# A change to a kernel

A Trainium2 kernel in raw Bass. Each change is traced through the code before it is run; then its result is given, and at the end why.

## The inputs

From the reference program:

~~~python
kernel_name = 'mk_xattn_ffn_d2_seqx_r8_f5d6c7'
~~~

The reference program's inputs, by name, type and shape:

~~~text
x: float32 [16, 100, 256]
ctx_512: float32 [16, 1444, 64]
L0_xattn_Wq: float32 [2048, 256]
L0_xattn_w_kc_q: float32 [16, 128, 192]
L0_xattn_w_kc_kv: float32 [16, 128, 64]
L0_xattn_W_qr: float32 [16, 192, 64]
L0_xattn_W_kr: float32 [16, 64, 64]
L0_xattn_Wo: float32 [256, 2048]
L0_ffn_router_w: float32 [8, 256]
L0_ffn_Wg: float32 [8, 688, 256]
L0_ffn_Wu: float32 [8, 688, 256]
L0_ffn_Wd: float32 [8, 256, 688]
L1_xattn_Wq: float32 [256, 256]
L1_xattn_Wkv_expand: float32 [512, 64]
L1_xattn_Wout: float32 [256, 256]
L1_ffn_gate_w: float32 [16, 256]
L1_ffn_w1: float32 [16, 256, 176]
L1_ffn_w2: float32 [16, 176, 256]
L1_ffn_sw1: float32 [1, 256, 176]
L1_ffn_sw2: float32 [1, 176, 256]
~~~

## The kernel

This version passes the check below. Parts that the changes do not touch are left out, as marked.

~~~python
from contextlib import ExitStack
import concourse.bass as bass
from concourse import mybir
ALU = mybir.AluOpType
ACT = mybir.ActivationFunctionType
F32 = mybir.dt.float32
F32R = mybir.dt.float32r
BF16 = mybir.dt.bfloat16
U32 = mybir.dt.uint32
AX = mybir.AxisListType
P = 128
B, S, D = 16, 100, 256
SK, DC = 1444, 64
# ... lines 14 to 18 left out
NC = B // CB
# ... lines 20 to 27 left out
TOK1 = P
# ... lines 29 to 31 left out
class Core:
    def __init__(self, nc, ctx):
        self.nc, self.ctx = nc, ctx
        self.banks = ctx.enter_context(nc.psum_tensor("banks", [P, 8, PSUM_COLS], F32))
        self.psum = [self.banks[:, i, :] for i in range(8)]
        self.stats = fixed(ctx, nc, "stats", [S, B, 6])
        self.sems = []
    def batch_stats(self, X, b):
        return self.nc.vector.bn_stats(self.stats[:, b, :], X[:, b, :])
    def sem(self, name):
        self.sems.append(self.nc.alloc_semaphore(name=name))
        return self.sems[-1]
# ... lines 44 to 47 left out
def fixed(ctx, nc, name, shape, dtype=F32):
    return ctx.enter_context(nc.sbuf_tensor(name, shape, dtype))
def as_f32(ap):
    return ap.bitcast(F32)
def layernorm(core, tag, X, XN, ident, XH, XL, known=0, loads=None, first=None, arrive=None, ident_in=None):
    nc, psum = core.nc, core.psum
    ring = XN.shape[1]
    with ExitStack() as ctx:
# ... lines 56 to 63 left out
        with nc.Block() as block:
# ... lines 65 to 69 left out
            def _(v):
# ... lines 71 to 77 left out
                def chained(ins):
                    nonlocal step
                    step += 1
                    ins.then_inc(dve, 1)
# ... lines 82 to 89 left out
                nc.vector.scalar_tensor_tensor(var, diff, 0.25, sq, ALU.mult, ALU.add).then_inc(var_ready, 1)
# ... lines 91 to 97 left out
                for b in range(B):
                    if b >= ring and b % CB == 0:
                        v.wait_ge(turned, ((b - ring) // CB + 1) * KD)
                    nc.vector.tensor_scalar(XN[:, b % ring, :], X[:, b, :], small[:, 0, b:b + 1], small[:, 3, b:b + 1],
                                            ALU.subtract, ALU.mult).then_inc(xn_ready, 1)
# ... lines 103 to 130 left out
def split_products(nc, out, parts, first=True, last=True):
# ... lines 132 to 134 left out
    for n, (lhs, rhs) in enumerate(todo):
        ins = nc.tensor.matmul(out, lhs, rhs, start=first and n == 0, stop=last and n == len(todo) - 1)
    return ins
class FoldInputs:
    def __init__(self, core, dram, arena):
        self.dram = dram
        at = 0
        def view(parts, inner):
            nonlocal at
            at += H * inner
            return arena[0:parts, at - H * inner:at].rearrange("p (h i) -> p h i", h=H)
        self.wq, self.wkq, self.wqr = view(K0, D), view(K0, DQ), view(R0, DQ)
        self.wkr, self.wo, self.wkv = view(R0, DC), view(K0, D), view(K0, DC)
        self.in_q = core.sem("fw_in_q")
        self.in_r = core.sem("fw_in_r")
        self.in_o = core.sem("fw_in_o")
    def load(self, sp):
        dram = self.dram
# ... lines 153 to 155 left out
        dram = self.dram
# ... lines 157 to 161 left out
    nc, psum = core.nc, core.psum
# ... lines 163 to 214 left out
class LatentKeys:
# ... lines 216 to 218 left out
    def __init__(self, core, ctx, dram, arena):
        nc = core.nc
        self.core, self.dram = core, dram
        at = 0
        def view(cols):
            nonlocal at
            at += cols
            return arena[:, at - cols:at]
        self.QS, self.QB = ([fixed(ctx, nc, name, [P, self.QW], F32R)] for name in ("QS0", "QB0"))
        self.KH, self.KB = ([fixed(ctx, nc, name, [P, SKP], F32R)] for name in ("KH0", "KB0"))
        self.KV = [view(KT * DC).rearrange("p (t c) -> p t c", t=KT)]
        self.raw, self.ropeT = (view(2 * SK).rearrange("p (r s) -> p r s", r=2) for _ in range(2))
        self.rawk, self.prodk = (view(KT * DC).rearrange("p (t c) -> p t c", t=KT) for _ in range(2))
        self.ropek = view(2 * KT * DC).rearrange("p (r t c) -> p r t c", r=2, t=KT)
        self.rest = arena[:, at:]
        self.prod = view(8 * CH)[0:HALF].rearrange("p (u n c) -> p u n c", u=2, n=4)
        self.rot = view(8 * CH)[0:HALF].rearrange("p (u n c) -> p u n c", u=4, n=2)
        self.consts = core.sem("at_consts")
        self.rows_set = core.sem("at_rowsset")
        self.pads = core.sem("at_pads")
        self.q_in = [core.sem(f"at_q{r}") for r in range(self.BUFS)]
        self.kv_in = core.sem("at_kvin")
        self.rot_step = core.sem("at_rotstep")
        self.kh_ready = core.sem("at_kh")
        self.k_ready = core.sem("at_k")
# ... lines 244 to 292 left out
    def rotate_part(self, eng, ops, b, i):
# ... lines 294 to 300 left out
        if i < 4:
            row = i // 2
            ins = ops.tensor_tensor(raw[:, row, half], raw[:, row, half], ropeT[:, row, half], ALU.mult)
        elif i < 6:
            a, z = (i - 4) * DC // 2, (5 - i) * DC // 2
            ins = ops.tensor_tensor(prodk[:, :, a:a + DC // 2], rawk[:, :, z:z + DC // 2],
                                    ropek[:, 1, :, a:a + DC // 2], ALU.mult)
        elif i == 6:
            parts_done(6)
            ins = ops.tensor_tensor(rawk, rawk, ropek[:, 0], ALU.mult)
        elif i < 9:
            half = slice((i - 7) * KR, (i - 6) * KR)
            parts_done(4)
            ins = ops.tensor_tensor(raw[:, 0, half], raw[:, 0, half], raw[:, 1, half], ALU.add)
        elif i == 9:
            parts_done(7)
            ins = ops.tensor_tensor(self.KV[r], rawk, prodk, ALU.add)
        else:
# ... lines 319 to 321 left out
            ins = ops.tensor_tensor(self.KB[r][DC:, half], raw[DC:, 0, half], as_f32(self.KH[r][DC:, half]), ALU.subtract)
        ins.then_inc(self.k_ready if i == self.ROT else self.rot_step, 1)
# ... lines 324 to 327 left out
def latent_queries(core, dram, XH, XL, AH, AL, M2, queries, normed, keys):
    nc, psum = core.nc, core.psum
    SLOTS, BUFS, TURNS = 2, 2, 4
    HP = H // 2
    with ExitStack() as ctx:
# ... lines 333 to 338 left out
        cleared = core.sem("lq_cleared")
# ... lines 340 to 348 left out
        with nc.Block() as block:
            @block.sync
            def _(sp):
                sp.dma_start(rope[:], dram["rope_q"]).then_inc(rope_in, 16)
                sp.wait_ge(zeros_set, 1)
                for rows in normed:
                    sp.dma_start(rows.rearrange("(b p) d -> p b d", p=Dispatch.PITCH)[S:],
                                 zeros[:].to_broadcast([Dispatch.PITCH - S, B, D])).then_inc(cleared, 16)
# ... lines 357 to 374 left out
                sp.wait_ge(cleared, 32)
# ... lines 376 to 450 left out
def latent_attention(core, X, ident, queries, recips, BB, keys):
    nc, psum, banks = core.nc, core.psum, core.banks
# ... lines 453 to 469 left out
    with ExitStack() as ctx:
        keys.more_buffers(ctx)
        QS, QB, KH, KB, KV = keys.QS, keys.QB, keys.KH, keys.KB, keys.KV
        R = fixed(ctx, nc, "R", [P, EB, 2, CH])
        EA = fixed(ctx, nc, "EA", [P, CH])
        ES = keys.rest[:, 12 * CH:16 * CH].rearrange("p (g o c) -> p g o c", g=2, o=2)
# ... lines 476 to 487 left out
        rows_in = core.sem("at_rowsin")
# ... lines 489 to 548 left out
        def max_pair(pe, b, i):
# ... lines 550 to 557 left out
            for f in pieces(i):
                t, j = divmod(f, KC)
                rows = slice((f % 2) * DC, (f % 2 + 1) * DC)
# ... lines 561 to 564 left out
        def turn_max(pe, b):
            pe.wait_ge(nm_ready, b_val(b) + 1)
            nc.tensor.transpose(psum[F0][0:QT, 0:P], NM[:, :], ident[:, :]).then_inc(turned, 1)
# ... lines 568 to 587 left out
        def sum_even(v, b, n):
# ... lines 589 to 592 left out
            if t == 0:
                ins = nc.vector.tensor_copy(acc, tile_of(n, 0))
            elif t < KT - 1:
                ins = nc.vector.tensor_tensor(acc, acc, tile_of(n, 0), ALU.add)
            else:
                if b is not FIRST:
                    v.wait_ge(sum_done, b_val(b) * 2 + (p - 1))
                ins = nc.vector.tensor_tensor(ES[:, p, 0, :], acc, tile_of(n, 0), ALU.add)
            ins.then_inc(even_sum, 1)
        def sum_odd(pool, b, n):
# ... lines 603 to 613 left out
            nc.gpsimd.tensor_tensor(out, first, tile_of(n, 1), ALU.add).then_inc(odd_sum, 1)
# ... lines 615 to 634 left out
        def divide(eng, ops, b):
# ... lines 636 to 638 left out
            ops.tensor_tensor(CT.rearrange("p h s -> p (h s)"), CU[b_mod(b)].rearrange("p g c -> p (g c)"),
                                    RS.rearrange("p h s -> p (h s)"), ALU.mult).then_inc(ct_ready, 1)
# ... lines 641 to 645 left out
        def add_output(v, b):
            v.wait_ge(out_ready, b_val(b) + 2)
            x = X[:, b_val(b), :]
            nc.vector.tensor_tensor(x, psum[F0 + 1][0:S, 0:D], x, ALU.add).then_inc(res_done, 1)
        class Batch:
            def __init__(self, turn, r):
                self.turn, self.r = turn + r // BUFS, r % BUFS
# ... lines 653 to 666 left out
        with nc.Block() as block:
            @block.sync
            def _(sp):
# ... lines 670 to 672 left out
                for r in range(1, BUFS):
                    sp.dma_start(as_f32(QB[r][0:DC, :]), as_f32(QB[0][0:DC, :])).then_inc(rows_in, 16)
                    sp.dma_start(as_f32(KB[r][0:DC, :]), as_f32(KB[0][0:DC, :])).then_inc(rows_in, 16)
                sp.wait_ge(rows_in, 64)
# ... lines 677 to 743 left out
            def _(pe):
# ... lines 745 to 772 left out
                def step(b, has_next, has_keys):
                    for m in range(NS // 2):
                        if has_next and m == 0:
                            if b is FIRST:
                                pe.wait_ge(pads, keys.PADS_FIRST + BUFS - 1)
                                pe.wait_ge(rows_in, 64)
# ... lines 779 to 851 left out
class Chain:
    def __init__(self, eng, sem):
        self.eng, self.sem, self.done = eng, sem, 0
    def apart(self, ins):
        self.done += 1
        ins.then_inc(self.sem, 1)
# ... lines 858 to 862 left out
class Dispatch:
    G = 4
    USED = 48
    PITCH = 128
    def __init__(self, core, keep, stage, dram, tag, X, ident, E, tok, grouped, normed, buffers=None):
        nc = core.nc
        self.core, self.dram, self.tag, self.X, self.ident, self.E = core, dram, tag, X, ident, E
        self.tok, self.tiles, self.grouped, self.normed = tok, most_tiles(E, tok), grouped, normed
        self.full = -(-B * S // tok)
        self.pieces = self.tiles * tok // P
        G, full, tiles, pieces = self.G, self.full, self.tiles, self.pieces
        self.w = fixed(keep, nc, tag + "w", [S, 4, B])
        self.slots = fixed(keep, nc, tag + "slots", [S, 2 * B], U32)
# ... lines 876 to 892 left out
        self.flat = fixed(stage, nc, tag + "flat", [E, B * S])
# ... lines 894 to 901 left out
        self.both = fixed(stage, nc, tag + "both", [S, B + 1, E], BF16)
# ... lines 903 to 905 left out
        self.before = fixed(stage, nc, tag + "before", [S, E, E])
# ... lines 907 to 909 left out
        self.slf = fixed(stage, nc, tag + "slf", [S, 2 * B])
# ... lines 911 to 933 left out
        self.flat_ready = core.sem(tag + "flat")
# ... lines 935 to 954 left out
    def store_rows(self, sp):
        sp.wait_ge(self.xn_ready, B)
        sp.dma_start(self.normed.rearrange("(b p) d -> p b d", p=self.PITCH)[0:S], self.XN[:]).then_inc(self.rows_stored, 16)
    def gpsimd(self, pool):
        iota = self.core.nc.gpsimd.iota
        iota(self.steps[:], [[self.tok, self.full]], base=0, channel_multiplier=0, allow_small_or_imprecise_dtypes=True).then_inc(self.numbered, 1)
# ... lines 961 to 969 left out
        nc, psum, E = self.core.nc, self.core.psum, self.E
# ... lines 971 to 1026 left out
        nc, psum = self.core.nc, self.core.psum
# ... lines 1028 to 1047 left out
    def vector(self, v):
        nc, psum, vec = self.core.nc, self.core.psum, self.core.nc.vector
        E, G, tiles, pieces, grouped, X, XN, w = self.E, self.G, self.tiles, self.pieces, self.grouped, self.X, self.XN, self.w
# ... lines 1051 to 1061 left out
        vec.scalar_tensor_tensor(var, diff, 0.25, sq, ALU.mult, ALU.add).then_inc(self.var_ready, 1)
# ... lines 1063 to 1073 left out
        for b in range(B):
            vec.tensor_scalar(XN[:, b, :], X[:, b, :], small[:, 0, b:b + 1], small[:, 3, b:b + 1],
                              ALU.subtract, ALU.mult).then_inc(self.xn_ready, 1)
# ... lines 1077 to 1120 left out
        vec.tensor_tensor(self.both[:, 0:B, :], one[:], two[:], ALU.add).then_inc(self.chosen, 1)
        if not grouped:
            vec.tensor_tensor(w[:, 0, :], top[:, :, 1], top[:, :, 0], ALU.subtract).then_inc(self.asked, 1)
        over, used, start, before, past, tef = self.over, self.used, self.start, self.before, self.past, self.tef
# ... lines 1125 to 1154 left out
        vec.tensor_tensor(self.KM[:], self.K[:], self.token[:].rearrange("p (m o) -> p m o", o=1).to_broadcast([S, 2 * B, pieces]),
                          ALU.mult).then_inc(self.k_known, 1)
        vec.tensor_scalar(self.KS[:], self.K[:], self.mine[:], None, ALU.mult).then_inc(self.k_known, 1)
# ... lines 1158 to 1180 left out
class GatedWeights:
# ... lines 1182 to 1184 left out
    def __init__(self, core, ctx, dram):
        nc = core.nc
        self.dram = dram
        self.up = fixed(ctx, nc, "m0_up", [P, E0, KD, self.NU, self.TR * self.NT])
        self.stage_d = [fixed(ctx, nc, f"m0_stage_d{u}", [self.TR, self.NT, D]) for u in range(self.BUFS)]
        self.landed = [core.sem(f"m0_landed{e}") for e in range(E0)]
        self.known = core.sem("m0_known")
        self.down_in = [core.sem(f"m0_down_in{u}") for u in range(self.BUFS)]
        flat = self.up[:].rearrange("p e k n i -> p (e k n i)")
        per_expert = KD * self.NU * self.TR * self.NT
        at = E0 * per_expert
        def place(parts, cols):
            nonlocal at
            at -= cols
            assert at >= self.EARLY * per_expert
            return flat[0:parts, at:at + cols]
        self.rows = place(S, B * D).rearrange("p (b d) -> p b d", b=B)
        self.places = place(S, B * P).bitcast(BF16).rearrange("p (m i) -> p m i", m=2 * B)
        self.back = flat[0:S, 0:B * 2 * D].rearrange("p (b n d) -> p b n d", b=B, n=2)
# ... lines 1204 to 1209 left out
    def load_down(self, sp, tile_expert, k):
        e = bass.ds(sp.value_load(tile_expert[0:1, k:k + 1], min_val=0, max_val=E0 - 1), 1)
        u = k % self.BUFS
        for rows in (slice(0, self.SPLIT_AT), slice(self.SPLIT_AT, self.TR)):
            sp.dma_start(self.stage_d[u][rows].rearrange("p t d -> p (t d)"),
                         self.dram["m0_down"][e, rows].rearrange("o p t d -> p (o t d)")).then_inc(self.down_in[u], 16)
class GatedRows:
    BUFS = 3
    def __init__(self, core, ctx):
        nc = core.nc
        self.xg = fixed(ctx, nc, "e0_xg", [P, self.BUFS, D])
        self.x_in = [core.sem(f"e0_x_in{u}") for u in range(self.BUFS)]
    def gather(self, pool, d, k):
        pool.indirect_dma_start(self.xg[:, k % self.BUFS, :], None, d.normed[:, :],
                                bass.IndirectOffsetOnAxis(d.source[:, k:k + 1], 0)).then_inc(self.x_in[k % self.BUFS], 16)
def gated_moe(core, dram, X, ident, normed, results, causal):
    nc = core.nc
    KEYS_FIRST = 5
    with ExitStack() as ctx:
        weights = GatedWeights(core, ctx, dram)
        rows = GatedRows(core, ctx)
# ... lines 1231 to 1271 left out
        gated_experts(core, X, ident, d, weights, rows, results, causal, latents)
def gated_experts(core, X, ident, d, weights, rows, results, causal, latents):
    nc, psum = core.nc, core.psum
    BUFS, NU, TR, NT, tiles = weights.BUFS, weights.NU, weights.TR, weights.NT, d.tiles
    tag, U, PARTS = "e0_", 2, 2
    PT, PC = NT // PARTS, TR * NT // PARTS
    UB, TB, XB, YB = 0, NU * PARTS, NU * PARTS + PARTS, NU * PARTS + PARTS + 1
    assert YB < 8
    with ExitStack() as ctx:
        UW, known, back = weights.up, weights.known, weights.back
        stage_d, down_in = weights.stage_d, weights.down_in
        UH, UL = (fixed(ctx, nc, tag + name, [P, KD, NU, TR * NT], F32R) for name in ("UH", "UL"))
        xg, x_in, XBUFS = rows.xg, rows.x_in, rows.BUFS
# ... lines 1285 to 1287 left out
        G = fixed(ctx, nc, tag + "G", [TOK0, PC])
# ... lines 1289 to 1303 left out
        back_in = [core.sem(f"{tag}back{b}") for b in range(B)]
        first_in = core.sem(tag + "first_in")
        added = core.sem(tag + "added")
        def part_of(c):
            return slice(c * PC, (c + 1) * PC)
        def expert_of(eng, k):
            return eng.value_load(d.tile_expert[0:1, k:k + 1], min_val=0, max_val=E0 - 1)
        def whole_part(e, i):
            return UW[:, bass.ds(e, 1), i % KD, :, part_of(i // KD)].rearrange("p o n i -> p (o n) i")
# ... lines 1313 to 1315 left out
        with nc.Block() as block:
            @block.sync
            def _(sp):
                for k in range(1, BUFS):
                    weights.load_down(sp, d.tile_expert, k)
                for e in range(weights.EARLY, E0):
                    weights.load_up(sp, e)
                for e in range(weights.EARLY, E0):
                    weights.announce(sp, e)
                for k in range(BUFS, tiles):
                    sp.wait_ge(down_done, (k - BUFS + 1) * PARTS)
                    weights.load_down(sp, d.tile_expert, k)
                    if k == 2 * BUFS:
                        causal.load(sp)
                for u, s in enumerate(stored):
                    sp.wait_ge(s, 16 * len(range(u, tiles, U)))
                for b in range(B):
                    sp.dma_start(back[:, b], of_choices(results)[:, :, b]).then_inc(back_in[b], 16)
            @block.gpsimd
            def _(pool):
                def send(k):
                    pool.wait_ge(y_done, k + 1)
                    pool.indirect_dma_start(results[:, :], bass.IndirectOffsetOnAxis(d.target[:, k:k + 1], 0),
                                            ys[k % U][:], None).then_inc(stored[k % U], 16)
                for k in range(1, XBUFS):
                    rows.gather(pool, d, k)
                for k in range(tiles):
                    if k + XBUFS < tiles:
                        pool.wait_ge(turned, k + 1)
                        rows.gather(pool, d, k + XBUFS)
# ... lines 1346 to 1349 left out
            def _(pe):
                def turn(k):
# ... lines 1352 to 1354 left out
                    for q in range(KD):
                        last = nc.tensor.transpose(psum[XB][:, q * P:(q + 1) * P], xg[:, k % XBUFS, q * P:(q + 1) * P], ident[:, :])
# ... lines 1357 to 1368 left out
                def turn_hidden(k, c):
# ... lines 1370 to 1372 left out
                    for t in range(PT):
                        last = nc.tensor.transpose(psum[TB + c][0:TR, t * TOK0:(t + 1) * TOK0], HF[:, c, t * TR:(t + 1) * TR], ident[:, :])
# ... lines 1375 to 1402 left out
                causal.project_values(pe, latents, range(B))
            @block.scalar
            def _(act):
# ... lines 1406 to 1450 left out
                causal.move_values(act)
            @block.vector
            def _(v):
# ... lines 1454 to 1461 left out
                def hidden(k, c):
# ... lines 1463 to 1465 left out
                    nc.vector.tensor_tensor(HF[:, c, :], psum[UB + c * NU + 1][:, 0:PC], G[:], ALU.mult).then_inc(h_ready, 1)
# ... lines 1467 to 1492 left out
                for b in range(B):
                    v.wait_ge(back_in[b], 16)
                    for n in range(2):
                        ins = nc.vector.scalar_tensor_tensor(X[:, b, :], back[:, b, n, :], d.w[:, 2 + n, b:b + 1],
                                                             X[:, b, :], ALU.mult, ALU.add)
                        ins.then_inc(added if n else first_in, 1)
                        if not n:
                            v.wait_ge(first_in, b + 1)
                    if b:
                        v.wait_ge(added, b)
                        core.batch_stats(X, b - 1)
class GroupedWeights:
    I, TR, NT = 176, 88, 2
    def __init__(self, core, ctx, dram):
        nc = core.nc
        self.dram = dram
        self.up = fixed(ctx, nc, "m1_up", [P, E1 + 1, KD, self.I])
        self.down = fixed(ctx, nc, "m1_down", [self.TR, E1 + 1, self.NT, D])
        self.loaded = nc.alloc_semaphore(name="m1_weights")
# ... lines 1512 to 1515 left out
                     self.dram["m1_down"].rearrange("e p t d -> p e (t d)")).then_inc(self.loaded, 16)
class GroupedRows:
    BUFS, EARLY = 6, 3
    def __init__(self, core, ctx):
        self.xg = fixed(ctx, core.nc, "g_xg", [P, self.BUFS, D])
        self.x_in = [core.sem(f"g_xin{u}") for u in range(self.BUFS)]
# ... lines 1522 to 1528 stand in the diff
    with ExitStack() as ctx:
        d = Dispatch(core, ctx, ctx, dram, "m1_", X, ident, E1, TOK1, True, normed, buffers)
        rows = GroupedRows(core, ctx)
        hidden = fixed(ctx, nc, "s_hidden", [TR, NT, B * S])
        shared = d.XN
        s_up = core.sem("s_up")
# ... lines 1535 to 1537 left out
        with nc.Block() as block:
# ... lines 1539 to 1543 left out
            def _(pool):
# ... lines 1545 to 1547 left out
                for k in range(rows.EARLY):
                    rows.gather(pool, d, k)
            @block.tensor
            def _(pe):
# ... lines 1552 to 1570 left out
                pe.wait_ge(weights.loaded, 32)
# ... lines 1572 to 1577 left out
                for m in range(HEAD, PAIRS):
                    shared_down(m)
            @block.scalar
            def _(act):
# ... lines 1582 to 1585 left out
                    nc.scalar.activation(hidden[:, t, c * CH:(c + 1) * CH], psum[SBANK + n % SB][0:TR, 0:CH],
                                         ACT.Silu).then_inc(s_hid, 1)
                act.wait_ge(d.rows_stored, 16)
                for m in range(PAIRS):
                    act.wait_ge(s_down, m + 1)
                    nc.scalar.activation(shared[:, 2 * m:2 * m + 2, :].rearrange("p b d -> p (b d)"),
                                         psum[SBANK + m % SB][0:S, 0:2 * D], ACT.Copy).then_inc(s_out, 1)
# ... lines 1593 to 1611 stand in the diff
        up_ready = core.sem("g_up")
        hid_ready = core.sem("g_hid")
        hid_turned = core.sem("g_hidturned")
        ht_ready = core.sem("g_ht")
# ... lines 1616 to 1635 stand in the diff
                    if k >= XBUFS:
                        pool.wait_ge(turned, k - XBUFS + 1)
# ... lines 1638 to 1647 stand in the diff
                    pe.wait_ge(x_in[k % XBUFS], 16 * (k // XBUFS + 1))
                    if k >= 2:
                        pe.wait_ge(xt_ready, k - 1)
                    for q in range(KD):
                        last = nc.tensor.transpose(psum[XB + k % 2][:, q * P:(q + 1) * P], xg[:, k % XBUFS, q * P:(q + 1) * P],
                                                   ident[:, :])
                    last.then_inc(turned, 1)
                def expert_of(k):
                    return bass.ds(pe.value_load(d.tile_expert[0:1, k:k + 1], min_val=0, max_val=E1 - 1), 1)
# ... lines 1657 to 1664 left out
                def turn_hidden(k):
# ... lines 1666 to 1668 left out
                    for t in range(NT):
                        last = nc.tensor.transpose(psum[TB + k % 2][0:TR, t * TOK1:(t + 1) * TOK1],
                                                   hid[:, k % 2, t * TR:(t + 1) * TR], ident[:, :])
                    last.then_inc(hid_turned, 1)
                def down(k, e):
                    pe.wait_ge(ht_ready, k + 1)
                    if k >= 2:
                        pe.wait_ge(y_done, k - 1)
                    for t in range(NT):
                        last = nc.tensor.matmul(psum[YB + k % 2][:, 0:D], ht[:, k % 2, t, :],
# ... lines 1679 to 1690 stand in the diff
                        down(k - 2, e_of.pop(k - 2))
                    if k + 2 < tiles:
                        e_of[k + 2] = expert_of(k + 2)
            @block.scalar
            def _(act):
                def silu(k):
                    act.wait_ge(up_ready, k + 1)
                    if k >= 2:
                        act.wait_ge(hid_turned, k - 1)
                    nc.scalar.activation(hid[:, k % 2, :], psum[HB + k % 2][:, 0:I], ACT.Silu).then_inc(hid_ready, 1)
                def hidden_out(k):
# ... lines 1702 to 1704 left out
                    nc.scalar.activation(ht[:, k % 2].rearrange("p t n -> p (t n)"), psum[TB + k % 2][0:TR, 0:NT * TOK1],
# ... lines 1706 to 1712 left out
            def _(v):
                def turned_out(k):
                    v.wait_ge(turned, k + 1)
                    if k >= 2:
                        v.wait_ge(up_ready, k - 1)
                    nc.vector.tensor_copy(xt[:, k % 2].rearrange("p q n -> p (q n)"), psum[XB + k % 2][:, 0:KD * TOK1]).then_inc(xt_ready, 1)
                def results_out(k):
                    v.wait_ge(down_done, k + 1)
# ... lines 1721 to 1744 stand in the diff
        self.dram = dram
        self.wk = fixed(ctx, nc, "c_wk", [DC, D])
        self.wv = fixed(ctx, nc, "c_wv", [DC, D])
        self.lat = fixed(ctx, nc, "c_lat", [DC, B * S])
        self.loaded = core.sem("ca_latents")
    def load(self, sp):
        for t, name in ((self.lat, "c_lat"), (self.wk, "c_wk"), (self.wv, "c_wv")):
            sp.dma_start(t[:], self.dram[name]).then_inc(self.loaded, 16)
class Causal:
    BANK, BANKS = 3, 5
    def __init__(self, core, ctx, dram):
        nc = core.nc
        self.core, self.dram = core, dram
        self.wq = fixed(ctx, nc, "c_wq", [P, KD, D])
        self.wo = fixed(ctx, nc, "c_wo", [P, KD, D])
        self.mask = fixed(ctx, nc, "c_mask", [S, S])
        self.blocks = fixed(ctx, nc, "c_blocks", [P, H // KD])
        self.KTT = fixed(ctx, nc, "c_KT", [P, KD, B * S])
        self.V = fixed(ctx, nc, "c_V", [S, B, D])
        self.loaded = nc.alloc_semaphore(name="ca_loaded")
        self.k_proj = core.sem("ca_kproj")
        self.k_moved = core.sem("ca_kmoved")
        self.v_proj = core.sem("ca_vproj")
        self.v_moved = core.sem("ca_vmoved")
# ... lines 1769 to 1772 left out
        nc, psum = self.core.nc, self.core.psum
# ... lines 1774 to 1781 left out
        nc, psum = self.core.nc, self.core.psum
# ... lines 1783 to 1788 left out
    def move_keys(self, act, pieces):
        for n in pieces:
            c, k = divmod(n, KD)
            act.wait_ge(self.k_proj, n + 1)
            self.core.nc.scalar.activation(self.KTT[:, k, c * CH:(c + 1) * CH],
                                           self.core.psum[self.BANK + n % self.BANKS][:, 0:CH], ACT.Copy).then_inc(self.k_moved, 1)
    def move_values(self, act):
        for b in range(B):
            act.wait_ge(self.v_proj, b + 1)
            self.core.nc.scalar.activation(self.V[:, b, :], self.core.psum[self.BANK + b % self.BANKS][0:S, 0:D],
                                           ACT.Copy).then_inc(self.v_moved, 1)
def causal_attention(core, dram, X, ident, causal, later):
    nc, psum = core.nc, core.psum
    HT = H // KD
    HB = HT // 2
    SCALE = HD ** -0.5
    wq, wo, mask, blocks, KTT, V = causal.wq, causal.wo, causal.mask, causal.blocks, causal.KTT, causal.V
    with ExitStack() as ctx:
# ... lines 1807 to 1809 left out
        with ExitStack() as rows:
            XH = fixed(rows, nc, "XH_c", [P, KD, B * S], F32R)
            XL = fixed(rows, nc, "XL_c", [P, KD, B * S], F32R)
            wqh = fixed(rows, nc, "c_wqh", [P, KD, D], F32R)
            wql = fixed(rows, nc, "c_wql", [P, KD, D], F32R)
            with ExitStack() as stage:
                XN = fixed(stage, nc, "XN_c", [S, B, D])
                layernorm(core, "ln2_", X, XN, ident, XH, XL, B - 1, later)
# ... lines 1818 to 1821 left out
            with nc.Block() as block:
                @block.tensor
                def _(pe):
                    pe.wait_ge(parts, 1)
                    for n, (k, c) in enumerate(tiles):
                        cols = slice(c * CH, (c + 1) * CH)
# ... lines 1828 to 1838 left out
                def _(v):
                    do = Chain(v, chain)
                    v.wait_ge(causal.loaded, 16 * 4)
                    do(nc.vector.tensor_scalar(wqh[:], wq[:], -SCALE, None, ALU.mult))
                    nc.vector.scalar_tensor_tensor(wql[:], wq[:], -SCALE, as_f32(wqh[:]), ALU.mult,
                                                   ALU.subtract).then_inc(parts, 1)
                    nc.vector.tensor_scalar(maskb[:], mask[:], -1.0, None, ALU.mult)
                    nc.vector.tensor_copy(identb[:], ident[0:S, 0:S])
# ... lines 1847 to 1855 left out
        PR = [fixed(ctx, nc, f"c_PR{u}", [S, HT, S]) for u in range(2)]
# ... lines 1857 to 1859 left out
        SC, TB, OB, LB = 0, 4, 6, 7
# ... lines 1861 to 1886 left out
        with nc.Block() as block:
            @block.tensor
            def _(pe):
# ... lines 1890 to 1901 left out
                def turn(n, u, first):
# ... lines 1903 to 1906 left out
                    for h in range(HT):
                        ins = nc.tensor.transpose(psum[TB + h // HB][0:S, (h % HB) * S:(h % HB + 1) * S], PR[u][:, h, :],
                                                  ident[0:S, 0:S])
                        if h % HB == HB - 1:
                            ins.then_inc(t_ready, 1)
                def values(i, n, u):
# ... lines 1913 to 1916 left out
                    for h in range(HT):
                        d = (u * HT + h) * HD
                        last = nc.tensor.matmul(psum[OB][0:S, d:d + HD], PT[u][:, h, :], V[:, i - 1, d:d + HD],
                                                start=True, stop=True)
                    last.then_inc(o_ready, 1)
                def step(i, w):
# ... lines 1923 to 1929 left out
                    if has(i, 2, B + 1):
# ... lines 1931 to 1933 left out
                        for k in range(KD):
                            last = nc.tensor.transpose(psum[LB][:, k * S:(k + 1) * S], O[:, k * P:(k + 1) * P], ident[0:S, 0:S])
# ... lines 1936 to 1983 left out
            def _(v):
                def operands(i, u):
# ... lines 1986 to 1988 left out
                    nc.vector.tensor_tensor(kb[u][:], KTT[:, u:u + 1, bass.ts(i, S)].to_broadcast([P, HT, S]),
                                            blocks[:].rearrange("p (h o) -> p h o", o=1).to_broadcast([P, HT, S]), ALU.mult)
                    nc.vector.tensor_copy(qb[u][:], QT[:, u, bass.ts(i, S)]).then_inc(ops_ready, 1)
# ... lines 1992 to 2008 left out
                def step(i, w):
# ... lines 2010 to 2027 left out
                    if has(i, 2, B + 1):
                        v.wait_ge(y_ready, i)
                        nc.vector.tensor_tensor(X[:, i - 2, :], psum[LB][0:S, 0:D], X[:, i - 2, :], ALU.add).then_inc(x_done, 1)
                    if has(i, 1, B):
# ... lines 2032 to 2035 left out
                        nc.vector.tensor_tensor(O[:].rearrange("p (h d) -> p h d", h=H),
                                                psum[OB][0:S, 0:D].rearrange("p (h d) -> p h d", h=H),
                                                rsum[:].rearrange("p (h o) -> p h o", o=1).to_broadcast([S, H, HD]),
                                                ALU.mult).then_inc(on_ready, 1)
# ... lines 2040 to 2044 left out
def model(nc, dram, out):
    with ExitStack() as ctx:
        core = Core(nc, ctx)
        X = fixed(ctx, nc, "X", [S, B, D])
        ident = fixed(ctx, nc, "ident", [P, P])
        rows_in = [core.sem(f"rows_in{c}") for c in range(NC)]
        ident_in = core.sem("ident_in")
        queries = nc.dram_tensor("queries", (B, P, H, S), F32).ap()
# ... lines 2053 to 2058 stand in the diff
            weights = FoldInputs(core, dram, arena)
            keys = LatentKeys(core, layer, dram, arena)
            def first_loads(sp):
                rows = dram["x"].rearrange("b s d -> s b d")
                for c in range(NC):
                    sp.dma_start(X[:, c * CB:(c + 1) * CB], rows[:, c * CB:(c + 1) * CB]).then_inc(rows_in[c], 16)
                sp.dma_start(ident[:], dram["ident"]).then_inc(ident_in, 16)
                weights.load(sp)
            with ExitStack() as stage:
# ... lines 2068 to 2072 left out
                with ExitStack() as norm:
                    XN = fixed(norm, nc, "XN_a", [S, 2 * CB, D])
                    layernorm(core, "ln0_", X, XN, ident, XH, XL, 0, first_loads, None, rows_in, ident_in)
                fold_weights(core, weights, AH, AL, M2, BB)
                latent_queries(core, dram, XH, XL, AH, AL, M2, queries, normed, keys)
            latent_attention(core, X, ident, queries, recips, BB, keys)
        core.release()
        causal = Causal(core, ctx, dram)
        gated_moe(core, dram, X, ident, normed[0], results[0], causal)
# ... lines 2082 to 2088 stand in the diff
    f = np.arange(length, dtype=np.float32)[:, None] * inv.astype(np.float32)[None, :]
    return np.repeat(np.sin(f), 2, axis=-1), np.repeat(np.cos(f), 2, axis=-1)
def layouts(inputs):
    import numpy as np
    a = {k: np.asarray(v) for k, v in inputs.items()}
    T = np.ascontiguousarray
    out = {
# ... lines 2096 to 2102 left out
        "ident": np.eye(P, dtype=np.float32),
# ... lines 2104 to 2125 left out
def more_layouts(a, out):
# ... lines 2127 to 2130 left out
    E, I, NI, TR = 8, 688, 696, 116
# ... lines 2132 to 2145 left out
    out["c_mask"] = np.triu(np.full((S, S), -3.0e38, np.float32), 1)
    out["c_blocks"] = np.repeat(np.eye(H // KD, dtype=np.float32), HD, axis=0)
    E, I, TR = 16, 176, 88
# ... lines 2149 to 2162 left out
def kernel(**inputs):
# ... lines 2164 to 2168 left out
    arrays, dram = {}, {}
    for name, a in layouts(inputs).items():
        a = _np.ascontiguousarray(a)
        arrays[f"in_{name}"] = a
        dram[name] = nc.dram_tensor(f"in_{name}", a.shape, _mybir.dt.from_np(a.dtype), kind="ExternalInput").ap()
    out = nc.dram_tensor("out", (B, S, D), F32, kind="ExternalOutput").ap()
    model(nc, dram, out)
    r = _run(nc, [arrays], core_ids=[0])
    return r.results[0]["out"]
~~~

## The check

Each version is built for the chip and then run in the instruction-level simulator with its race detector on. The run must end, and the outputs must be finite and agree with the reference within bounds. A version can fail by a data race, a semaphore race, a deadlock, NaN or inf, wrong values, a read of memory that it has not written, or a refusal by the build. The simulator fills memory that was never written with NaN and refuses most reads of bytes that still belong to an earlier tile.

## Change 1, to the kernel above

~~~diff
--- before.py
+++ after.py
@@ -1522,7 +1522,79 @@
     def gather(self, pool, d, k):
         pool.indirect_dma_start(self.xg[:, k % self.BUFS, :], None, d.normed[:, :],
                                 bass.IndirectOffsetOnAxis(d.source[:, k:k + 1], 0)).then_inc(self.x_in[k % self.BUFS], 16)
-def grouped_moe(core, dram, X, ident, normed, results, weights, buffers, out):
+class FlatTokens:
+    PIECES, RING = -(-B * S // P), 8
+    FULL = B * S // P
+    REST = B * S - FULL * P
+    def __init__(self, core, ctx, dram):
+        nc = core.nc
+        self.dram = dram
+        self.X = fixed(ctx, nc, "f_X", [P, self.PIECES, D])
+        self.back = fixed(ctx, nc, "f_back", [P, self.RING, 2, D])
+        self.w = fixed(ctx, nc, "f_w", [P, 2, self.PIECES])
+        self.slots = fixed(ctx, nc, "f_slots", [P, 2, self.PIECES], U32)
+        self.standing = fixed(ctx, nc, "f_standing", [2 * B, 2, S])
+        self.lying = fixed(ctx, nc, "f_lying", [self.PIECES, 2, 2, P])
+        self.bank = core.psum[2][:, 256:]
+        self.core = core
+        self.cleared = core.sem("f_cleared")
+        self.lists_turned = core.sem("f_liststurned")
+        self.lists_moved = core.sem("f_listsmoved")
+        self.lists_out = core.sem("f_listsout")
+        self.lists_in = core.sem("f_listsin")
+        self.back_turned = core.sem("f_backturned")
+        self.lists_ready = core.sem("f_listsready")
+        self.rows_out = core.sem("f_rowsout")
+        self.rows_in = core.sem("f_rowsin")
+    def height(self, j):
+        return P if j < self.FULL else self.REST
+    def turn_lists(self, d, ident):
+        nc = self.core.nc
+        nc.tensor.transpose(self.bank[0:2 * B, 0:S], d.slf[:], ident[0:S, 0:S])
+        nc.tensor.transpose(self.bank[0:2 * B, S:2 * S], d.w[:, 2:4, :].rearrange("s n b -> s (n b)"),
+                            ident[0:S, 0:S]).then_inc(self.lists_turned, 1)
+    def move_lists(self, v):
+        nc = self.core.nc
+        nc.vector.memset(self.lying[:], 0.0).then_inc(self.cleared, 1)
+        v.wait_ge(self.lists_turned, 1)
+        nc.vector.tensor_copy(self.standing[:].rearrange("n k s -> n (k s)"), self.bank[0:2 * B, 0:2 * S]).then_inc(self.lists_moved, 1)
+    def store_lists(self, sp):
+        sp.wait_ge(self.lists_moved, 1)
+        for kind, name in enumerate(("slots", "w")):
+            sp.dma_start(self.dram[name].rearrange("n (b s) -> (n b) s", s=S), self.standing[:, kind, :]).then_inc(self.lists_out, 16)
+    def load_lists(self, sp):
+        sp.wait_ge(self.lists_out, 32)
+        sp.wait_ge(self.cleared, 1)
+        full = self.FULL * P
+        for kind, name in enumerate(("slots", "w")):
+            at = self.dram[name]
+            sp.dma_start(self.lying[0:self.FULL, kind], at[:, 0:full].rearrange("n (j p) -> j n p", p=P)).then_inc(self.lists_in, 16)
+            sp.dma_start(self.lying[self.FULL:, kind, :, 0:self.REST],
+                         at[:, full:].rearrange("(o n) p -> o n p", o=1)).then_inc(self.lists_in, 16)
+    def turn_back(self, pe, ident):
+        nc, J = self.core.nc, self.PIECES
+        pe.wait_ge(self.lists_in, 64)
+        pe.wait_ge(self.lists_moved, 1)
+        for kind in range(2):
+            for n in range(2):
+                at = (kind * 2 + n) * J
+                last = nc.tensor.transpose(self.bank[:, at:at + J], self.lying[:, kind, n, :], ident[0:J, 0:J])
+        last.then_inc(self.back_turned, 1)
+    def lists_back(self, v):
+        nc, J = self.core.nc, self.PIECES
+        v.wait_ge(self.back_turned, 1)
+        for kind, to in enumerate((self.slots, self.w)):
+            nc.vector.tensor_copy(to[:].rearrange("p n j -> p (n j)"),
+                                  self.bank[:, kind * 2 * J:(kind + 1) * 2 * J]).then_inc(self.lists_ready, 1)
+    def store_rows(self, sp, X, m):
+        rows = slice(2 * m, 2 * m + 2)
+        sp.dma_start(self.dram["x"].rearrange("(b s) d -> s b d", s=S)[:, rows], X[:, rows, :]).then_inc(self.rows_out, 16)
+    def load_rows(self, sp):
+        sp.wait_ge(self.rows_out, 16 * (B // 2))
+        full = self.FULL * P
+        sp.dma_start(self.X[:, 0:self.FULL, :], self.dram["x"][0:full].rearrange("(j p) d -> p j d", p=P)).then_inc(self.rows_in, 16)
+        sp.dma_start(self.X[0:self.REST, self.FULL, :], self.dram["x"][full:]).then_inc(self.rows_in, 16)
+def grouped_moe(core, dram, X, ident, normed, results, weights, buffers, flat_dram, out):
     nc, psum = core.nc, core.psum
     UW, DW, I, TR, NT = weights.up, weights.down, weights.I, weights.TR, weights.NT
     NU, PAIRS, HEAD, SB, SBANK = NC * NT, B // 2, B // 2 - 2, 5, 3
@@ -1593,19 +1665,19 @@
             @block.vector
             def _(v):
                 d.vector(v)
-        grouped_experts(core, X, ident, d, shared, weights, rows, results, out)
-def grouped_experts(core, X, ident, d, shared, weights, rows, results, out):
+        grouped_experts(core, X, ident, d, shared, weights, rows, results, flat_dram, out)
+def grouped_experts(core, X, ident, d, shared, weights, rows, results, flat_dram, out):
     nc, psum = core.nc, core.psum
     UW, DW, I, TR, NT, tiles = weights.up, weights.down, weights.I, weights.TR, weights.NT, d.tiles
     xg, x_in, XBUFS, YBUFS = rows.xg, rows.x_in, rows.BUFS, 4
     XB, HB, TB, YB = 0, 2, 4, 6
-    PAIRS, ADD_AT = B // 2, 3
+    PAIRS, ADD_AT, LISTS_AT, BACK_AT = B // 2, 3, 2, 16
     with ExitStack() as ctx:
         xt = fixed(ctx, nc, "g_xt", [P, 2, KD, TOK1])
         hid = fixed(ctx, nc, "g_hid", [P, 2, I])
         ht = fixed(ctx, nc, "g_ht", [TR, 2, NT, TOK1])
         ys = fixed(ctx, nc, "g_ys", [P, YBUFS, D])
-        back = fixed(ctx, nc, "g_back", [S, B, 2, D])
+        flat = FlatTokens(core, ctx, flat_dram)
         s_added = core.sem("g_sadded")
         turned = core.sem("g_turned")
         xt_ready = core.sem("g_xt")
@@ -1616,20 +1688,29 @@
         down_done = core.sem("g_down")
         y_done = core.sem("g_y")
         stored = [core.sem(f"g_stored{u}") for u in range(YBUFS)]
-        back_in = [core.sem(f"g_back{b}") for b in range(B)]
+        back_in = [core.sem(f"g_back{j}") for j in range(flat.PIECES)]
         first_in = core.sem("g_firstin")
         added = core.sem("g_added")
         written = core.sem("g_written")
         with nc.Block() as block:
             @block.sync
             def _(sp):
+                flat.store_lists(sp)
                 for k in range(tiles):
                     sp.wait_ge(y_done, k + 1)
                     sp.dma_start(results[k * TOK1:(k + 1) * TOK1], ys[:, k % YBUFS, :]).then_inc(stored[k % YBUFS], 16)
-                for b in range(B):
-                    sp.wait_ge(added, b + 1)
-                    sp.dma_start(out[b], X[:, b, :]).then_inc(written, 16)
-                sp.wait_ge(written, 16 * B)
+                    if ADD_AT <= k < ADD_AT + PAIRS:
+                        sp.wait_ge(s_added, k - ADD_AT + 1)
+                        flat.store_rows(sp, X, k - ADD_AT)
+                    if k == LISTS_AT:
+                        flat.load_lists(sp)
+                    if k == ADD_AT + PAIRS + 3:
+                        flat.load_rows(sp)
+                tokens = out.rearrange("b s d -> (b s) d")
+                for j in range(flat.PIECES):
+                    sp.wait_ge(added, j + 1)
+                    sp.dma_start(tokens[j * P:j * P + flat.height(j)], flat.X[0:flat.height(j), j, :]).then_inc(written, 16)
+                sp.wait_ge(written, 16 * flat.PIECES)
             @block.gpsimd
             def _(pool):
                 for k in range(rows.EARLY, tiles):
@@ -1638,10 +1719,13 @@
                     rows.gather(pool, d, k)
                 for u in range(YBUFS):
                     pool.wait_ge(stored[u], 16 * len(range(u, tiles, YBUFS)))
-                for b in range(B):
+                pool.wait_ge(flat.lists_ready, 2)
+                for j in range(flat.PIECES):
+                    if j >= flat.RING:
+                        pool.wait_ge(added, j - flat.RING + 1)
                     for n in range(2):
-                        pool.indirect_dma_start(back[:, b, n, :], None, results[0:tiles * TOK1, :],
-                                                bass.IndirectOffsetOnAxis(d.slots[:, n * B + b:n * B + b + 1], 0)).then_inc(back_in[b], 16)
+                        pool.indirect_dma_start(flat.back[0:flat.height(j), j % flat.RING, n, :], None, results[0:tiles * TOK1, :],
+                                                bass.IndirectOffsetOnAxis(flat.slots[0:flat.height(j), n, j:j + 1], 0)).then_inc(back_in[j], 16)
             @block.tensor
             def _(pe):
                 def turn(k):
@@ -1679,12 +1763,15 @@
                                                 DW[:, e, t, :].rearrange("p o d -> p (o d)"), start=t == 0, stop=t == NT - 1)
                     last.then_inc(down_done, 1)
                 e_of = {k: expert_of(k) for k in range(2)}
+                flat.turn_lists(d, ident)
                 turn(0)
                 for k in range(tiles + 2):
                     if k + 1 < tiles:
                         turn(k + 1)
                     if k < tiles:
                         up(k, e_of[k])
+                    if k == BACK_AT:
+                        flat.turn_back(pe, ident)
                     if 1 <= k <= tiles:
                         turn_hidden(k - 1)
                     if k >= 2:
@@ -1721,24 +1808,29 @@
                     if k >= YBUFS:
                         v.wait_ge(stored[k % YBUFS], 16 * (k // YBUFS))
                     nc.vector.tensor_copy(ys[:, k % YBUFS, :], psum[YB + k % 2][:, 0:D]).then_inc(y_done, 1)
+                flat.move_lists(v)
                 turned_out(0)
                 for k in range(tiles + 2):
                     if k + 1 < tiles:
                         turned_out(k + 1)
                     if k >= 2:
                         results_out(k - 2)
+                    if k == BACK_AT + 1:
+                        flat.lists_back(v)
                     if ADD_AT <= k < ADD_AT + PAIRS:
                         rows = slice(2 * (k - ADD_AT), 2 * (k - ADD_AT) + 2)
                         nc.vector.tensor_tensor(X[:, rows, :], X[:, rows, :], shared[:, rows, :], ALU.add).then_inc(s_added, 1)
-                v.wait_ge(s_added, PAIRS)
-                for b in range(B):
-                    v.wait_ge(back_in[b], 32)
+                v.wait_ge(flat.rows_in, 32)
+                v.wait_ge(flat.lists_ready, 2)
+                for j in range(flat.PIECES):
+                    v.wait_ge(back_in[j], 32)
+                    rows = slice(0, flat.height(j))
                     for n in range(2):
-                        ins = nc.vector.scalar_tensor_tensor(X[:, b, :], back[:, b, n, :], d.w[:, 2 + n, b:b + 1],
-                                                             X[:, b, :], ALU.mult, ALU.add)
+                        ins = nc.vector.scalar_tensor_tensor(flat.X[rows, j, :], flat.back[rows, j % flat.RING, n, :], flat.w[rows, n, j:j + 1],
+                                                             flat.X[rows, j, :], ALU.mult, ALU.add)
                         ins.then_inc(added if n else first_in, 1)
                         if not n:
-                            v.wait_ge(first_in, b + 1)
+                            v.wait_ge(first_in, j + 1)
 class CausalLatents:
     def __init__(self, core, ctx, dram):
         nc = core.nc
@@ -2053,6 +2145,8 @@
         recips = nc.dram_tensor("recips", (B, H, S), F32).ap()
         normed = [nc.dram_tensor(f"normed{i}", (Dispatch.PITCH * B, D), F32).ap() for i in range(2)]
         results = [nc.dram_tensor(f"results{i}", (RESULTS, D), F32).ap() for i in range(2)]
+        flat = {"x": nc.dram_tensor("flat_x", (B * S, D), F32).ap(), "w": nc.dram_tensor("flat_w", (2, B * S), F32).ap(),
+                "slots": nc.dram_tensor("flat_slots", (2, B * S), F32).ap()}
         with ExitStack() as layer:
             BB = fixed(layer, nc, "BB", [P, H // 2, D])
             arena = fixed(layer, nc, "arena", [P, ARENA])
@@ -2082,7 +2176,7 @@
         grouped = GroupedWeights(core, ctx, dram)
         causal_attention(core, dram, X, ident, causal, grouped.load)
         core.release()
-        grouped_moe(core, dram, X, ident, normed[1], results[1], grouped, (causal.V, causal.KTT), out)
+        grouped_moe(core, dram, X, ident, normed[1], results[1], grouped, (causal.V, causal.KTT), flat, out)
 def rope_tables(length, dim):
     import numpy as np
     inv = (np.float32(1.0) / np.power(np.float32(10000.0), np.arange(0, dim, 2, dtype=np.float32) / np.float32(dim)))
~~~

### Trace

1. The hunks in order:
   - `FlatTokens`: new SBUF tensors `f_X`, `f_back`, `f_w`, `f_slots`, `f_standing`, `f_lying`; nine semaphores; `self.bank = core.psum[2][:, 256:]`; helpers.
   - `grouped_moe` and `grouped_experts`: new argument `flat_dram`; `LISTS_AT = 2`, `BACK_AT = 16`; `g_back` gives way to `flat`.
   - `back_in`: 16 semaphores become `PIECES`.
   - sync block: lists and rows stored and reloaded, output written in flat pieces.
   - gpsimd: gathers go to `flat.back` in a ring of 8.
   - tensor: `turn_lists` before the loop, `turn_back` after `up(16)`.
   - vector: `move_lists`, `lists_back` at k = 17, new final loop; the `s_added` wait is removed.
   - `model`: three DRAM tensors and the new call argument.

2. Shapes. B*S = 1600, so `PIECES` = 13, `FULL` = 12, `REST` = 64. `turn_lists` turns `d.slf[:]` [100, 32] into columns 0:100 and `d.w[:, 2:4, :]` [100, 32] into 100:200, both on partitions 0:32. `standing` is [32, 2, 100], so the copy fits. The view `"n (b s) -> (n b) s"` has strides 1600 and 100 with 16 b's, which merge to 32 rows of 100. On reload, piece j < 12 receives [12, 2, 128]; piece 12 receives [1, 2, 64]. The shapes agree.

3. Who fills `lying` in full? `memset(self.lying[:], 0.0)` covers the tail of piece 12, and `load_lists` waits `cleared` at 1 before its DMAs. `turn_back` waits `lists_in` at 64, the total of four DMAs. Columns are `(kind * 2 + n) * 13`, ending at 52. `lists_back` copies 26 columns per kind, casting to U32 for the slots. All bytes have a writer.

4. Does `d.slf` still exist, with the slot numbers? `Dispatch(core, ctx, ctx, ...)` gives keep and stage the same context, so it lives. Its last writes are in omitted lines; nothing printed contradicts the layout of `d.slots`.

5. Space. `g_back` took 16*2*256*4 = 32768 bytes per partition. The new set is 13312 + 16384 + 104 + 104 + 800 + 2048 = 32752. Growth is nil apart from alignment padding, and the whole total cannot be formed from the printed lines.

6. Sync loop for deadlock. `store_lists` waits `lists_moved`, from `move_lists`, which waits `lists_turned` from PE before `turn(0)`; no cycle. At k = 2 `load_lists` needs `lists_out` 32. At k = 3 the wait is `s_added` 1, made in vector iteration 3, while `y_done` 4 already comes from iteration 5. At k = 10 it is `s_added` 8. At k = 14 `load_rows` waits `rows_out` 128 = 8*16. PE's `lists_in` wait at k = 16 needs only sync iteration 2. All are met.

7. The removed `v.wait_ge(s_added, PAIRS)`: vector no longer updates `X` in the last loop. `store_rows` waits `s_added` m + 1 before reading pair m, and `flat.X` is filled after all stores. The final loop waits `rows_in` 32. Closed.

8. Ring. At j = 8 the pool waits `added` 1, so slot 0 was consumed; at j = 12 it waits 5, freeing slot 4. Each `back_in[j]` gets two DMAs, 32. The second product waits `first_in` j + 1; output piece j waits `added` j + 1. Each DMA wait takes the full count, as the Trainium skill asks in its page on DMA.

9. Bank 2 at the start. `turn_lists` writes bank 2 columns 256:456, and vector reads them. `HB = 2`, so `up(0)` also writes bank 2. Can it run beside `move_lists`' copy? The printed `turned_out(0)` follows the copy on vector, and `up(0)` consumes `xt`, whose producer raises `xt_ready`. The wait itself is in omitted lines, but this data dependency orders it; VectorE's queue is strict FIFO. It closes.

10. Bank 2 at k = 16. PE order: `turn(17)`, `up(16)`, `turn_back`, `turn_hidden(15)`, `down(14)`. `up(16)` targets `HB + 16 % 2` = bank 2. ACT's `silu(16)` waits `up_ready` 17 and then reads `psum[HB + k % 2][:, 0:I]`, bank 2 columns 0:176, all 128 partitions. `turn_back` waits only `lists_in` 64 and `lists_moved` 1, both met long before. Its four transposes write bank 2 columns 256:308, partitions 0:128. Is there a wait on `hid_ready` 17 between? None stands in `turn_back`. The same completed `up(16)` releases the ACT read while PE goes straight on to write. The bytes differ, but the Trainium skill's PSUM page says a TensorE write and a ScalarE read in one bank and quadrant collide, disjoint columns included.

11. Vector at k = 17: `turned_out(18)`, `results_out(15)`, then `lists_back`, which reads bank 2 after `back_turned` 1. PE at k = 18 issues `up(18)` into bank 2. Its operand `xt` comes from `turned_out(18)`, which stands before `lists_back`, so `xt_ready` 19 does not cover the read. `results_out(15)` waits `down_done` 16, from `down(15)` in PE's iteration 17; PE then has only `expert_of(19)` and `turn(19)` before `up(18)`. No printed increment follows `lists_back` that PE waits for (`lists_ready` is waited by pool and vector alone). A second pair, VectorE read and TensorE write in one bank, is unordered. `lists_back` may also meet the tail of `silu(16)`.

12. Accumulation bits. `turn_back` clears bank 2's bits after `up(16)` has closed its group, and data stays; values are not harmed in that way.

13. Weighing. Lists, rows, ring, counts and space hold. The bank shared between the hidden products and the turned lists is not guarded at k = 16 and 17–18, and the first pair starts from the same event, so overlap is expected on ordinary schedules. Disjoint columns leave doubt only if the detector looks at bytes alone. The forecast is a PSUM bank conflict.

Verdict before the run: it fails with a data race (chance of passing: 36 in 100).

### Result

The version failed with a data race.

~~~text
PsumBankConflict: PSUM bank conflict (core 0): Activation READ(banks) and the earlier PE WRITE(banks) both use PSUM bank 2, partitions 0-31, and nothing orders them: the earlier instruction is PE instruction #6624 and engine Activation is only synchronized with PE instructions through #6620.
Prior Instruction I-24080 :  PE Matmult out=[dt.float32@banks_set+1319:[[4096, 128], [1, 13]]] in=[dt.float32@ident_set:[[128, 13], [1, 13]], dt.float32@f_lying_set+384:[[512, 13], [1, 128]]] start_tensor_calc=True stop_tensor_calc=True is_transpose=True tile_size=(32, 128) tile_position=(0, 0)  update:S[f_backturned]++1
Current Instruction I-25344 : ACT Activation wait:S[g_hidturned]>=15 out=[dt.float32@g_hid_set:[[352, 128], [1, 176]]] in=[dt.float32@banks_set+1024:[[4096, 128], [1, 176]], 0, 1, 0] func=ActivationFunctionType.Silu  update:S[g_hid]++1
~~~

## Trying a fix

Step 10's fault: PE #6624 is the fourth `turn_back` transpose (column 256 + 39), and ACT, synchronized through #6620 only, is `silu(16)`. Step 11's pair needs mending too, so both turning and reading go before `up(16)`, between `hid_ready` 15 and `lists_ready` 2.

~~~diff
--- before.py
+++ after.py
@@ -1769,8 +1769,10 @@
                     if k + 1 < tiles:
                         turn(k + 1)
+                    if k == BACK_AT:
+                        pe.wait_ge(hid_ready, k - 1)
+                        flat.turn_back(pe, ident)
+                        pe.wait_ge(flat.lists_ready, 2)
                     if k < tiles:
                         up(k, e_of[k])
-                    if k == BACK_AT:
-                        flat.turn_back(pe, ident)
                     if 1 <= k <= tiles:
                         turn_hidden(k - 1)
@@ -1814,8 +1816,8 @@
                     if k + 1 < tiles:
                         turned_out(k + 1)
+                    if k == BACK_AT:
+                        flat.lists_back(v)
                     if k >= 2:
                         results_out(k - 2)
-                    if k == BACK_AT + 1:
-                        flat.lists_back(v)
                     if ADD_AT <= k < ADD_AT + PAIRS:
                         rows = slice(2 * (k - ADD_AT), 2 * (k - ADD_AT) + 2)
~~~

`silu(14)` ends before the transposes, and both copies end before `up(16)` and thus `silu(16)`. The new risk is a cycle: `lists_back` now precedes `results_out(14)`, whose `down_done` 15 comes later on PE. `turned_out(17)` needs only `turn(17)` and `up(15)`, both already issued, so no cycle forms. No space is added. A later fault in the untested final gathers or flat rows is what remains. Chance of passing: 88 in 100.

The patched version passed the check.

The run confirms that the order ends the conflict and that no cycle forms; the patched version was not run on a chip. The patch cures the fault and leaves the lists in bank 2. It gives up overlap: PE stands before `up(16)` until both copies of `lists_back` end. The added `hid_ready` wait likely repeats one in the left-out part of `turn_hidden`: `turn_hidden(14)` reads the output of `silu(14)` and stands before the moved `turn_back` on PE. No run tested that wait alone. No other place is shown to need mending.

## Why change 1 failed

The deciding rule is on the Trainium skill's PSUM page and in the message: two engines may not touch one bank and quadrant at once, even at disjoint columns.

Before the change, the printed accesses to bank 2 in this loop were the hidden products and `silu`'s reads. `act.wait_ge(up_ready, k + 1)` put each read after its product, and a wait on `hid_ready` in the left-out part of `up` likely kept the next product behind the read. Neither wait covers a transpose issued after `up(16)`.

By that page an overlap on a chip raises `PSUM_COLLISION` and mostly gives the reader wrong data; not run.

The trace in hindsight. The forecast was right, by the real cause, and step 10 decided it. One aside is likely false. Step 11 says "`lists_back` may also meet the tail of `silu(16)`": `results_out(15)` first waits for `down_done` 16, and `down(15)` stands behind `turn_hidden(16)`, which consumes that silu's output (its wait is left out). Step 11's sentence that no printed increment which PE waits for follows `lists_back` is too wide: the `y_done` of `results_out(16)` follows it, and `down(18)` waits for that. It holds for PE's waits up to `up(18)`, which is all that its conclusion needs. That other pair, `lists_back` against `up(18)`, is not in the message; the patched version closes it too, since `lists_back` ends before `up(16)`. Step 9 rests on a left-out wait in `up`; the patched version adds nothing there and passes. Step 13's doubt is settled: the message names a bank and partitions 0-31, although the two accesses share no column.

To carry over. When new PE writes are placed in unused columns of a PSUM bank that a pipeline already uses, check each ACT and VectorE access to that bank in the same 32-partition quadrants: it must be ordered against the new writes on both sides, by a wait or a chain of waits, however disjoint the columns.
